# A change to a kernel

A Trainium2 kernel in raw Bass. Each change is traced through the code before it is run; then its result is given, and at the end why.

## The inputs

From the reference program:

~~~python
kernel_name = 'mk_decoder_preln_d2_seqx_r8_7ea5e7'
~~~

The reference program's inputs, by name, type and shape:

~~~text
x: float32 [32, 128, 128]
ctx_1024: float32 [32, 128, 128]
mask_1x1xSxS2_fk0: float32 [1, 1, 128, 128]
L0_attn_w_qkv: float32 [384, 128]
L0_attn_w_out: float32 [128, 128]
L0_xattn_Wo: float32 [128, 128]
L0_ffn_gate_kernel: float32 [128, 16]
L0_ffn_gate_bias: float32 [16]
L0_ffn_w_gate: float32 [16, 128, 64]
L0_ffn_w_up: float32 [16, 128, 64]
L0_ffn_w_down: float32 [16, 64, 128]
L0_ffn_sw_gate: float32 [128, 128]
L0_ffn_sw_up: float32 [128, 128]
L0_ffn_sw_down: float32 [128, 128]
L1_attn_Wq: float32 [128, 128]
L1_attn_Wk: float32 [128, 128]
L1_attn_Wv: float32 [128, 128]
L1_attn_Wo: float32 [128, 128]
L1_xattn_Wq: float32 [128, 128]
L1_xattn_Wk: float32 [128, 128]
L1_xattn_Wv: float32 [128, 128]
L1_xattn_Wo: float32 [128, 128]
L1_xattn_bo: float32 [128]
L1_ffn_gate: float32 [128, 8]
L1_ffn_experts_w1: float32 [8, 128, 512]
L1_ffn_experts_w2: float32 [8, 512, 128]
L1_ffn_experts_w3: float32 [8, 128, 512]
~~~

## The kernel

This version passes the check below. Parts that the changes do not touch are left out, as marked.

~~~python
from contextlib import ExitStack
import numpy as np
import concourse.bass as bass
from concourse import mybir
F32 = mybir.dt.float32
BF16 = mybir.dt.bfloat16
I32 = mybir.dt.int32
ALU = mybir.AluOpType
ACT = mybir.ActivationFunctionType
AX = mybir.AxisListType
B, S, D = 32, 128, 128
H, HD = 16, 8
GB = 4
# ... lines 14 to 19 stand in the diff
MASKED = -1e9
SLOTS = 6
STACK = SLOTS * HD
ONE_SIDE = (0, 0, 0, 1, 1, 2)
OTHER_SIDE = (0, 1, 2, 0, 1, 0)
PAIRS = H // 2
LN_EPS = 1e-5
DEN_EPS = 1e-8
E1, M1 = 16, 64
E2, M2 = 8, 512
C1 = E1 * M1 // 128
KEEP2 = 2
TOKENS = B * S
ROW = D + 2
DEST, WEIGHT = D, D + 1
REGION = TOKENS + S
TILES = TOKENS * KEEP2 // S + E2
GROUP_SENT = 16 * GB * KEEP2
QT = 4
TABLE_STEPS = 17
FAR = 65536.0
W1_LOADS = 21
SELF, CROSS, MOE, LINEAR, MASKX, ROUTE, ADD = range(7)
CHUNKS = {MOE: C1 + 1}
ATTN = (SELF, CROSS, LINEAR, MASKX)
STARTS = {"xupd": 1}
PARTS_AT = {
    SELF:   {0: (0, 1), 1: (2,), 2: (3,), 5: (5,)},
    CROSS:  {0: (0,), 1: (1,)},
    LINEAR: {0: (0, 1), 1: (2,), 2: (3,), 3: (4,), 5: (5,)},
    MASKX:  {0: (0,), 1: (1,), 2: (2,), 3: (3,), 5: (5,)},
}
PER_GROUP = {
# ... lines 53 to 59 left out
    "xTe":    (1, 0, 1, 1, 1, 1, 0),
    "ctx":    (0, 16, 0, 0, 16, 0, 0),
    "cT":     (0, 1, 0, 0, 1, 0, 0),
    "cTe":    (0, 0, 0, 0, 1, 0, 0),
    "q":      (1, 0, 0, 1, 1, 0, 0),
    "qe":     (1, 1, 0, 1, 1, 0, 0),
    "qf":     (0, 0, 0, 1, 0, 0, 0),
    "qr":     (1, 1, 0, 1, 1, 0, 0),
    "qp":     (2, 2, 0, 2, 2, 0, 0),
    "qst":    (96, 96, 0, 96, 96, 0, 0),
    "k":      (1, 0, 0, 1, 1, 0, 0),
    "ke":     (1, 1, 0, 1, 1, 0, 0),
    "kf":     (0, 0, 0, 1, 0, 0, 0),
    "kr":     (1, 1, 0, 1, 1, 0, 0),
    "kp":     (2, 2, 0, 2, 2, 0, 0),
    "kst":    (96, 96, 0, 96, 96, 0, 0),
    "phi":    (0, 0, 0, 4, 0, 0, 0),
    "v":      (1, 0, 0, 1, 1, 0, 0),
    "ve":     (1, 1, 0, 1, 1, 0, 0),
    "spread": (64, 64, 0, 64, 64, 0, 0),
# ... lines 80 to 86 stand in the diff
    "pte":    (UN, UN, 0, 0, UN, 0, 0),
    "pv":     (UN, UN, 0, UN, UN, 0, 0),
    "ot":     (GB, GB, 0, GB, GB, 0, 0),
    "oq":     (GB, GB, 0, GB, GB, 0, 0),
    "den":    (0, 0, 0, GB, 0, 0, 0),
    "rden":   (GB, GB, 0, GB, GB, 0, 0),
    "on":     (GB, GB, 0, GB, GB, 0, 0),
    "oT":     (1, 1, 0, 1, 1, 0, 0),
    "oTe":    (1, 1, 0, 1, 1, 0, 0),
    "y":      (1, 1, 0, 1, 1, 0, 0),
    "bias":   (0, 0, 0, 0, 1, 0, 0),
    "lg":     (0, 0, 1, 0, 0, 1, 0),
    "lge":    (0, 0, 0, 0, 0, 1, 0),
    "route":  (0, 0, 25, 0, 0, 18, 0),
    "rexp":   (0, 0, 1, 0, 0, 1, 0),
    "comb":   (0, 0, 1, 0, 0, 0, 0),
    "combT":  (0, 0, 1, 0, 0, 0, 0),
    "combTe": (0, 0, 1, 0, 0, 0, 0),
    "pay":    (0, 0, 0, 0, 0, 2, 0),
    "payw":   (0, 0, 0, 0, 0, 1, 0),
# ... lines 107 to 109 left out
    "back":   (0, 0, 0, 0, 0, 0, 32),
# ... lines 111 to 120 left out
def decoder(nc, x, ctx, mask, w_qkv, w_out, x0_wo, gate1, bias1, w_gate1, w_up1, w_down1, s_gate1,
            s_up1, s_down1, l_wq, l_wk, l_wv, l_wo, m_wq, m_wk, m_wv, m_wo, m_bo, gate2, e_w1, e_w2,
            e_w3, ident, causal, tri, sel1, before_t, starts, steps, dests, padding, out):
    with ExitStack() as stack:
        def sb(name, shape, dt=F32):
            return stack.enter_context(nc.sbuf_tensor(name, shape, dt))
        def ps(name, shape, dt=F32):
            return stack.enter_context(nc.psum_tensor(name, shape, dt))
        def semaphore(name):
            return stack.enter_context(nc.semaphore("s_" + name))
# ... lines 131 to 139 left out
        s_cT = semaphore("cT")
        s_cTe = semaphore("cTe")
        s_q = semaphore("q")
        s_qe = semaphore("qe")
        s_qf = semaphore("qf")
        s_qr = semaphore("qr")
        s_qp = semaphore("qp")
        s_qst = semaphore("qst")
        s_k = semaphore("k")
        s_ke = semaphore("ke")
        s_kf = semaphore("kf")
        s_kr = semaphore("kr")
        s_kp = semaphore("kp")
        s_kst = semaphore("kst")
        s_phi = semaphore("phi")
        s_v = semaphore("v")
        s_ve = semaphore("ve")
        s_spread = semaphore("spread")
        s_s = semaphore("s")
# ... lines 159 to 164 stand in the diff
        s_pte = semaphore("pte")
        s_pv = semaphore("pv")
        s_ot = semaphore("ot")
        s_oq = semaphore("oq")
        s_den = semaphore("den")
        s_rden = semaphore("rden")
        s_on = semaphore("on")
        s_oT = semaphore("oT")
        s_oTe = semaphore("oTe")
        s_y = semaphore("y")
        s_bias = semaphore("bias")
        s_lg = semaphore("lg")
        s_lge = semaphore("lge")
        s_route = semaphore("route")
        s_rexp = semaphore("rexp")
        s_comb = semaphore("comb")
        s_combT = semaphore("combT")
        s_combTe = semaphore("combTe")
        s_gate = semaphore("gate")
        s_up = semaphore("up")
# ... lines 185 to 196 left out
        s_back = semaphore("back")
# ... lines 198 to 212 left out
        def at(name, st, g, k):
            rate = PER_GROUP[name]
            value = STARTS.get(name, 0) + NG * sum(rate[:st]) + rate[st] * g + k
            return max(value, 0) if isinstance(value, int) else value
# ... lines 217 to 231 left out
        score = ps("score", [128, 2, UW])
        turned = ps("turned", [128, UW])
        front = ps("front", [128, GT])
        back = ps("back", [128, GT])
# ... lines 236 to 252 left out
        T = work[:, 0:4 * UW].rearrange("p (r c) -> p r c", r=4)
        PT = work[:, 4 * UW:6 * UW].rearrange("p (r c) -> p r c", r=2)
        OT = work[:, 6 * UW:7 * UW].rearrange("p (r c) -> p r c", r=2)
        O = work[:, 7 * UW:8 * UW].rearrange("p (r b c) -> p r b c", r=2, b=GB)
        OdT = work[:, 8 * UW:9 * UW].rearrange("p (r c) -> p r c", r=2)
        sg = work[:, 0:GT * 2].rearrange("p (r c) -> p r c", r=2)
        gu = work[:, GT * 2:GT * 4].rearrange("p (r c) -> p r c", r=2)
        hid = work[:, GT * 4:GT * 6].rearrange("p (r c) -> p r c", r=2)
        wide = work[:, GT * 6:GT * 10]
        wraw = sb("wraw", [128, 9, D])
        wT = sb("wT", [128, 9, D])
        wm = sb("wm", [128, 4, D])
        bo = sb("bo", [128, D])
        mneg = sb("mneg", [128, D])
        cm = sb("cm", [128, D])
        idf = sb("idf", [128, 128])
        idb = sb("idb", [128, 128], BF16)
        tr = sb("tr", [128, 16, 16])
        stats = sb("stats", [128, GB, 6])
        mv = sb("mv", [128, 2, GB, 2])
        veps = sb("veps", [128, GB])
        half = sb("half", [128, GB])
        rstd = sb("rstd", [128, 2, GB])
        negm = sb("negm", [128, 2, UH])
        shifts = sb("shifts", [128, 2, UH])
        den = sb("den", [128, H])
        rden = sb("rden", [128, H])
        sel = sb("sel1s", [128, C1, 128], BF16)
        gw = {MOE: sb("gw1", [128, E1]), ROUTE: sb("gw2", [128, E2])}
        earlier = sb("earlier", [128, 2, 128], BF16)
        start_r = sb("start_r", [128, E2])
        base = sb("base", [128, E2])
        step_r = sb("step_r", [128, 32 + TILES])
        dest = sb("dest", [128, B, KEEP2])
        chosen = sb("chosen", [128, 2, GB * E2], BF16)
        indexf = sb("indexf", [128, GB, KEEP2])
        index = sb("index", [128, 2, GB, KEEP2], I32)
        yindex = sb("yindex", [128, QT], I32)
        tl = sb("tl", [1, 8, TILES])
        table = sb("table", [1, 2 * TILES + E2], I32)
        bias_r = sb("bias_r", [128, E1])
        wg1 = sb("wg1", [128, E1 * M1 + 128])
        wu1 = sb("wu1", [128, E1 * M1 + 128])
        wd1 = sb("wd1", [128, C1 + 1, D])
        wg2 = heavy[:, 0:WE]
        wu2 = heavy[:, WE:2 * WE]
        wd2 = heavy[:, 2 * WE:3 * WE]
# ... lines 300 to 345 left out
        def _(sp):
# ... lines 347 to 355 left out
            sp.dma_start(bo[:, :], m_bo.rearrange("(a d) -> a d", a=1).broadcast_to([128, D])).then_inc(s_w1, 16)
            sp.dma_start(mneg[:, :], mask[0, 0]).then_inc(s_w1, 16)
            sp.dma_start(cm[:, :], causal).then_inc(s_w1, 16)
            sp.dma_start(tr[:, :, :], tri.rearrange("(a j) i -> a j i", a=1).broadcast_to([128, 16, 16])).then_inc(s_w1, 16)
            sp.dma_start(gw[MOE][:, :], gate1).then_inc(s_w1, 16)
            sp.dma_start(gw[ROUTE][:, :], gate2).then_inc(s_w1, 16)
            sp.dma_start(start_r[:, :], starts.rearrange("(a e) -> a e", a=1).broadcast_to([128, E2])).then_inc(s_w1, 16)
            sp.dma_start(base[:, :], starts.rearrange("(a e) -> a e", a=1).broadcast_to([128, E2])).then_inc(s_w1, 16)
            sp.dma_start(step_r[:, :], steps.rearrange("(a e) -> a e", a=1).broadcast_to([128, 32 + TILES])).then_inc(s_w1, 16)
            sp.dma_start(dest[:, :, :], dests).then_inc(s_w1, 16)
            sp.dma_start(routed[E2 * REGION:, :], padding[E2 * S:, :]).then_inc(s_pad, 16)
            sp.dma_start(bias_r[:, :], bias1.rearrange("(a d) -> a d", a=1).broadcast_to([128, E1])).then_inc(s_w1, 16)
# ... lines 368 to 373 left out
            def context(st, g, p):
                sp.wait_ge(s_cT, at("cT", st, g - 1, 0))
                settle(sp, "sp")
                if st == CROSS:
# ... lines 378 to 383 left out
            def slots(st, op, part):
                side = ONE_SIDE if op == (QRY if st == LINEAR else KEY) else OTHER_SIDE
                to = staged[op].rearrange("(h s d) t -> s h d t", s=SLOTS, d=HD)
                return [(to[i], parts[:, op, part, :]) for i in range(SLOTS) if side[i] == part]
            def stack_up(st, op, p):
                rows = staged[op].rearrange("(a i r) t -> i r a t", i=2, r=STACK)
                if op == (QRY if st == LINEAR else KEY):
# ... lines 391 to 430 left out
            def spreading(st, g, p):
                if st == CROSS:
# ... lines 433 to 438 left out
            for st in ATTN:
                if st in (CROSS, MASKX):
                    context(st, 0, 0)
                spreading(st, 0, 0)
                def body(g, p, first, last):
                    if not last:
                        if st in (CROSS, MASKX):
# ... lines 446 to 448 left out
            sp.wait_ge(s_s, at("s", MASKX, NG, 0))
# ... lines 450 to 469 left out
            def bring(g, p):
                sp.wait_ge(s_xupd, at("xupd", ADD, g - 1, 0))
                settle(sp, "sp")
                sp.wait_ge(s_back, at("back", ADD, g, 0))
# ... lines 474 to 490 left out
        def _(pool):
# ... lines 492 to 502 left out
            def values(st, g, p):
                pool.wait_ge(s_ctx, at("ctx", st, g, 16))
                pool.wait_ge(s_pv, at("pv", st, g - 1, 0))
                settle(pool, "pool")
                pool.tensor_copy(V[:, p, :, :, 0:HD], crow[:, p, :, :].rearrange("p b (h d) -> p b h d", d=HD)).then_inc(s_ve, 1)
            def query_parts(st, g):
                pool.wait_ge(s_qr, at("qr", st, g, 1))
                pool.wait_ge(s_qst, at("qst", st, g, 0))
                settle(pool, "pool")
                pool.tensor_copy(parts[:, QRY, 1, :], rest[:, QRY, :]).then_inc(s_qp, 1)
                pool.wait_ge(s_qp, at("qp", st, g, 1))
                pool.tensor_tensor(parts[:, QRY, 2, :], rest[:, QRY, :], parts[:, QRY, 1, :], ALU.subtract).then_inc(s_qp, 1)
            def key_parts(st, g):
                pool.wait_ge(s_kr, at("kr", st, g, 1))
                pool.wait_ge(s_kst, at("kst", st, g, 0))
                settle(pool, "pool")
                pool.tensor_copy(parts[:, KEY, 1, :], rest[:, KEY, :]).then_inc(s_kp, 1)
                pool.wait_ge(s_kp, at("kp", st, g, 1))
                pool.tensor_tensor(parts[:, KEY, 2, :], rest[:, KEY, :], parts[:, KEY, 1, :], ALU.subtract).then_inc(s_kp, 1)
            def operand_parts(st, g):
                if st == CROSS:
                    key_parts(st, g)
                    query_parts(st, g)
# ... lines 526 to 531 stand in the diff
                pool.wait_ge(s_payw, at("payw", ROUTE, g, 1))
                settle(pool, "pool")
                pool.wait_ge(s_index, at("index", ROUTE, g, 1))
                settle(pool, "pool")
                for b in range(GB):
                    for c in range(KEEP2):
                        pool.indirect_dma_start(out=routed, out_offset=bass.IndirectOffsetOnAxis(ap=index[:, p, b, c:c + 1], axis=0),
                                                in_=pay[:, p, b, c, :], in_offset=None).then_inc(s_sent[p], 16)
            for st in range(ADD):
                rsqrt(st, 0, 0)
                if st in ATTN:
                    operand_parts(st, 0)
                if st == CROSS:
                    values(st, 0, 0)
# ... lines 546 to 555 stand in the diff
            def send(t, q, first, last):
                pool.wait_ge(s_yw, 2 * (t + 1))
                settle(pool, "pool")
                pool.indirect_dma_start(out=outputs, out_offset=bass.IndirectOffsetOnAxis(ap=yindex[:, q:q + 1], axis=0),
                                        in_=t_y[:, q, :], in_offset=None).then_inc(s_ysent[q], 16)
            tiles(pool, send)
        @block.scalar
        def _(act):
            for n in range(3):
                act.wait_ge(s_wT, n + 1)
                act.activation(wT[:, 3 * n:3 * n + 3, :], front[:, 0:3 * D].rearrange("p (a b) -> p a b", a=3), ACT.Copy).then_inc(s_wTe, 1)
            def features():
                act.activation(phi_e[:, :], front[:, :], ACT.Exp).then_inc(s_phi, 1)
                act.activation(phi_r[:, :], front[:, :], ACT.Relu).then_inc(s_phi, 1)
            def first_query_part(st, g, rows):
                act.wait_ge(s_qst, at("qst", st, g, 0))
                act.activation(parts[:, QRY, 0, :], rows, ACT.Copy).then_inc(s_qe, 1)
            def first_key_part(st, g, rows):
                act.wait_ge(s_kst, at("kst", st, g, 0))
                act.activation(parts[:, KEY, 0, :], rows, ACT.Copy).then_inc(s_ke, 1)
            def front_part(st, g, p, k):
                if k == 0 and st == MASKX:
                    act.wait_ge(s_cT, at("cT", st, g, 1))
                    act.activation(cT[:, p, :], front[:, :], ACT.Copy).then_inc(s_cTe, 1)
                if k == 0 and st == CROSS:
                    act.wait_ge(s_cT, at("cT", st, g, 1))
                    first_key_part(st, g, front[:, :])
                if k == 1:
                    act.wait_ge(s_xT, at("xT", st, g, 1))
                    if st == CROSS:
                        first_query_part(st, g, front[:, :])
                    else:
                        act.activation(xT[:, p, :], front[:, :], ACT.Copy).then_inc(s_xTe, 1)
                if k == 2 and st in (SELF, MASKX):
                    act.wait_ge(s_q, at("q", st, g, 1))
                    first_query_part(st, g, front[:, :])
                if k == 2 and st == LINEAR:
                    act.wait_ge(s_q, at("q", st, g, 1))
                    act.wait_ge(s_kf, at("kf", st, g, 0))
                    features()
                if k == 3 and st in (SELF, MASKX):
                    act.wait_ge(s_k, at("k", st, g, 1))
                    first_key_part(st, g, front[:, :])
                if k == 3 and st == LINEAR:
                    act.wait_ge(s_k, at("k", st, g, 1))
                    act.wait_ge(s_qf, at("qf", st, g, 1))
                    features()
                    first_query_part(st, g, src[:, p, :])
                if k == 4 and st == LINEAR:
                    act.wait_ge(s_kf, at("kf", st, g, 1))
                    first_key_part(st, g, dense[:, p, :])
# ... lines 607 to 624 stand in the diff
            def copy_out(st, g, b):
# ... lines 626 to 642 stand in the diff
                    for k in PARTS_AT[st].get(t, ()):
                        front_part(st, g + 1, 1 - p, k)
                if t == 4 and not first:
                    act.wait_ge(s_oT, at("oT", st, g - 1, 1))
                    act.activation(OdT[:, 1 - p, :], front[:, :], ACT.Copy).then_inc(s_oTe, 1)
            def attention(st):
                for k in range(6):
                    front_part(st, 0, 0, k)
                def body(g, p, first, last):
                    for t in range(UN):
                        slot(st, g, p, t, first, last, False)
                groups(act, body)
                for t in range(5):
                    slot(st, NG, NG % 2, t, False, True, True)
            def experts(st):
                def routing(g, p, k):
                    if k == 0:
                        act.wait_ge(s_xT, at("xT", st, g, 1))
                        act.activation(xT[:, p, :], front[:, :], ACT.Copy).then_inc(s_xTe, 1)
                    if k == 1:
                        n = GB * NE[st]
                        act.wait_ge(s_lg, at("lg", st, g, 1))
                        act.activation(lr[:, 0, 0:n], front[:, 0:n], ACT.Exp, scale=-1.0).then_inc(s_rexp, 1)
# ... lines 666 to 671 left out
                def body(g, p, first, last):
                    for c in range(CHUNKS[st]):
# ... lines 674 to 678 left out
                        act.activation(sg[:, c % 2, :], score[:, 0, (c % 2) * GT:(c % 2 + 1) * GT], ACT.Silu).then_inc(s_silu, 1)
                groups(act, body)
            def route():
                st = ROUTE
                def fill(g, p):
# ... lines 684 to 686 left out
                    act.activation(pay[:, p, :, :, 0:D], xn[:, p, :, :].unsqueeze(2).broadcast_to([128, GB, KEEP2, D]), ACT.Copy).then_inc(s_pay, 1)
# ... lines 688 to 693 left out
                def body(g, p, first, last):
                    n = GB * E2
                    act.wait_ge(s_route, at("route", st, g, 2))
                    act.activation(lr[:, 3, 0:n], lr[:, 2, 0:n], ACT.Exp).then_inc(s_rexp, 1)
# ... lines 698 to 701 left out
            def routed_experts():
# ... lines 703 to 705 left out
                def body(t, q, first, last):
# ... lines 707 to 710 left out
                    act.activation(t_sg[:, p, :], score[:, 0, p * M2:(p + 1) * M2], ACT.Silu).then_inc(s_tsilu, 1)
# ... lines 712 to 715 left out
            attention(SELF)
            attention(CROSS)
            experts(MOE)
            attention(LINEAR)
            attention(MASKX)
# ... lines 721 to 723 left out
        def _(pe):
# ... lines 725 to 739 left out
            def front_free(st, g):
                if st != CROSS:
# ... lines 742 to 745 left out
            def front_part(st, g, p, k, tail):
                own = st in (SELF, LINEAR)
                if k == 0:
                    front_free(st, g)
                    if st in (CROSS, MASKX):
# ... lines 751 to 754 left out
                if k == 1:
                    if st == MASKX:
                        pe.wait_ge(s_cTe, at("cTe", st, g, 1))
                    if st == CROSS:
                        pe.wait_ge(s_kr, at("kr", st, g, 1))
                    transposed_x(st, g, p)
                if k == 2 and st != CROSS:
                    pe.wait_ge(s_xTe, at("xTe", st, g, 1))
                    w = {SELF: wT[:, WQ, :], LINEAR: wT[:, LQ, :], MASKX: wm[:, MQ, :]}[st]
                    pe.matmul(front[:, :], w, xT[:, p, :], start=True, stop=True).then_inc(s_q, 1)
                if k == 3 and st != CROSS:
                    if st == LINEAR:
                        pe.wait_ge(s_phi, at("phi", st, g, 2))
                    else:
                        pe.wait_ge(s_qr, at("qr", st, g, 1))
                    w = {SELF: wT[:, WK, :], LINEAR: wT[:, LK, :], MASKX: wm[:, MK, :]}[st]
                    pe.matmul(front[:, :], w, (xT if own else cT)[:, p, :], start=True, stop=True).then_inc(s_k, 1)
                if k == 5 and st != CROSS:
                    if st == LINEAR:
                        pe.wait_ge(s_phi, at("phi", st, g, 4))
                    else:
                        pe.wait_ge(s_kr, at("kr", st, g, 1))
                    if tail:
                        pe.wait_ge(s_oTe, at("oTe", st, g - 2, 1))
                    w = {SELF: wT[:, WV, :], LINEAR: wT[:, LV, :], MASKX: wm[:, MV, :]}[st]
                    for b in range(GB):
                        m = pe.matmul(front[:, b * D:(b + 1) * D], (xT if own else cT)[:, p, b * S:(b + 1) * S], w, start=True, stop=True)
                    m.then_inc(s_v, 1)
            def scores(st, g, p, t):
                if t == 0:
# ... lines 785 to 794 stand in the diff
                    a = UH // 2 * u + q
# ... lines 796 to 801 stand in the diff
                    m = pe.transpose(turned[:, h * S:(h + 1) * S], T[:, t % 4, h * S:(h + 1) * S], idf[:, :])
                m.then_inc(s_pt, 1)
            def weigh(st, g, p, t):
                b, u = t // 2, t % 2
                if st == LINEAR:
                    pe.wait_ge(s_t, at("t", st, g, t + 1))
                else:
                    pe.wait_ge(s_pte, at("pte", st, g, t + 1))
                if t == 0:
                    pe.wait_ge(s_ve, at("ve", st, g, 1))
                if u == 0:
                    pe.wait_ge(s_on, at("on", st, g, b))
                for i in range(UH):
                    h = UH * u + i
                    j, s = h % 4, h // 4
                    mov = T[:, t % 4, i * S:(i + 1) * S] if st == LINEAR else PT[:, t % 2, i * S:(i + 1) * S]
                    m = pe.matmul(back[32 * j:32 * j + HD + 1, s * S:(s + 1) * S], V[:, p, b, h, :], mov, start=True, stop=True)
                m.then_inc(s_pv, 1)
            def token_rows(st, g, b):
                pe.wait_ge(s_ot, at("ot", st, g, b + 1))
                for s in range(4):
                    m = pe.transpose(back[:, s * 128:(s + 1) * 128], OT[:, b % 2, s * S:(s + 1) * S], idf[:, :])
                m.then_inc(s_oq, 1)
            def out_rows(st, g, p, others):
                pe.wait_ge(s_on, at("on", st, g, GB))
                if others:
                    if st == CROSS:
                        pe.wait_ge(s_qr, at("qr", st, g + 2, 1))
                    elif st == LINEAR:
# ... lines 831 to 837 left out
            def project(st, g, p, others):
                pe.wait_ge(s_oTe, at("oTe", st, g, 1))
                if others and st != CROSS:
                    pe.wait_ge(s_ve, at("ve", st, g + 2, 1))
                w = {SELF: wT[:, WOUT, :], CROSS: wT[:, XWO, :], LINEAR: wT[:, LO, :], MASKX: wm[:, MO, :]}[st]
# ... lines 843 to 845 left out
            def slot(st, g, p, t, first, last, flush):
                if not flush:
                    scores(st, g, p, t)
                if t % 2 == 1:
                    if t >= 5 and not flush:
                        token_rows(st, g, (t - 5) // 2)
                    elif t < 5 and not first:
                        token_rows(st, g - 1, (t + UN - 5) // 2)
                if st != LINEAR:
                    if t >= 2:
                        if not flush:
                            turn(st, g, t - 2)
                    elif not first:
                        turn(st, g - 1, t + UN - 2)
                if not last and not flush:
# ... lines 861 to 866 left out
                if t >= 3:
                    if not flush:
                        weigh(st, g, p, t - 3)
                elif not first:
                    weigh(st, g - 1, 1 - p, t + UN - 3)
            def attention(st):
                if st > 0:
                    pe.wait_ge(s_xupd, at("xupd", st, 0, 0))
                if st == MASKX:
# ... lines 876 to 878 left out
                def body(g, p, first, last):
                    for t in range(UN):
# ... lines 881 to 884 left out
            def experts(st):
# ... lines 886 to 900 left out
                def chunk(g, p, c):
# ... lines 902 to 904 left out
                    pe.matmul(score[:, 0, (c % 2) * GT:(c % 2 + 1) * GT], wg1[:, cols], xT[:, p, :], start=True, stop=True).then_inc(s_gate, 1)
                    pe.wait_ge(s_gu, at("gu", st, pg, pc + 1))
                    pe.matmul(score[:, 1, (c % 2) * GT:(c % 2 + 1) * GT], wu1[:, cols], xT[:, p, :], start=True, stop=True).then_inc(s_up, 1)
# ... lines 908 to 912 left out
                def down(g, c):
# ... lines 914 to 921 left out
                    for b in range(GB):
                        m = pe.matmul(back[:, b * D:(b + 1) * D], rows[:, c % 2, b * S:(b + 1) * S], wd1[:, c, :],
# ... lines 924 to 942 left out
            def route():
                st = ROUTE
                def logits(g, p):
                    pe.wait_ge(s_xTe, at("xTe", st, g, 1))
                    for b in range(GB):
                        m = pe.matmul(back[:, b * E2:(b + 1) * E2], xT[:, p, b * S:(b + 1) * S], gw[st][:, :], start=True, stop=True)
                    m.then_inc(s_lg, 1)
                def places(g, p):
                    pe.wait_ge(s_chosen, at("chosen", st, g, 1))
                    ch = chosen[:, p, :].rearrange("p (b e) -> p b e", b=GB)
                    for b in range(GB + 1):
                        if b < GB:
                            m = pe.matmul(score[:, 0, b * E2:(b + 1) * E2], earlier[:, 0, :], ch[:, b, :], start=True, stop=(b == 0))
                        for a in range(b):
                            m = pe.matmul(score[:, 0, b * E2:(b + 1) * E2], earlier[:, 1, :], ch[:, a, :], start=(b == GB and a == 0), stop=(a == b - 1))
# ... lines 958 to 966 left out
            def routed_experts():
# ... lines 968 to 979 left out
                def down(t, p, col):
# ... lines 981 to 983 left out
                    for c in range(M2 // 128):
                        m = pe.matmul(back[:, 0:D], t_hT[:, p, c * 128:(c + 1) * 128], wd2[:, bass.ds(col + c * D, D)],
# ... lines 986 to 992 left out
                def body(t, q, first, last):
# ... lines 994 to 998 left out
                    pe.matmul(score[:, 0, p * M2:(p + 1) * M2], xT[:, p, 0:S], wg2[:, bass.ds(col, M2)], start=True, stop=True).then_inc(s_tg, 1)
# ... lines 1000 to 1005 left out
                    pe.matmul(score[:, 1, p * M2:(p + 1) * M2], xT[:, p, 0:S], wu2[:, bass.ds(col, M2)], start=True, stop=True).then_inc(s_tu, 1)
# ... lines 1007 to 1011 left out
            attention(SELF)
            attention(CROSS)
            experts(MOE)
            attention(LINEAR)
            attention(MASKX)
# ... lines 1017 to 1019 left out
        def _(dve):
            dve.memset(heavy[:, 0:2 * WE], 0.0).then_inc(s_zero, 1)
            dve.memset(back[:, :], 0.0).then_inc(s_zero, 1)
# ... lines 1023 to 1026 left out
            def statistics(st, g, p):
                if st > SELF:
# ... lines 1029 to 1039 left out
                dve.tensor_scalar(veps[:, :], mv[:, p, :, 1], LN_EPS, None, ALU.add).then_inc(s_veps, 1)
            def normalise(st, g, p):
                dve.wait_ge(s_rstd, at("rstd", st, g, 1))
                xg = rows(g)
                for b in range(GB):
                    dve.tensor_scalar(xn[:, p, b, :], xg[:, b, :], mv[:, p, b, 0:1], rstd[:, p, b:b + 1], ALU.subtract, ALU.mult).then_inc(s_xn, 1)
# ... lines 1046 to 1053 left out
            def front_part(st, g, p, k):
                if k == 0 and st == CROSS:
                    key_rest(st, g, front[:, :])
                if k == 1 and st == CROSS:
                    query_rest(st, g, front[:, :])
                if k == 2 and st in (SELF, MASKX):
                    query_rest(st, g, front[:, :])
                if k == 3 and st in (SELF, MASKX):
                    key_rest(st, g, front[:, :])
                if k == 2 and st == LINEAR:
                    dve.wait_ge(s_phi, at("phi", st, g, 2))
                    dve.scalar_tensor_tensor(src[:, p, :], phi_e[:, :], 1.0, phi_r[:, :], ALU.min, ALU.add).then_inc(s_qf, 1)
                if k == 3 and st == LINEAR:
                    dve.wait_ge(s_phi, at("phi", st, g, 4))
                    dve.scalar_tensor_tensor(dense[:, p, :], phi_e[:, :], 1.0, phi_r[:, :], ALU.min, ALU.add).then_inc(s_kf, 1)
                    query_rest(st, g, src[:, p, :])
                if k == 4 and st == LINEAR:
                    key_rest(st, g, dense[:, p, :])
            def scores(st, g, t, between):
                dve.wait_ge(s_s, at("s", st, g, t + 1))
                sv = score[:, t % 2, :].rearrange("p (h k) -> p h k", h=UH)
                tv = T[:, t % 4, :].rearrange("p (h k) -> p h k", h=UH)
                nm = negm[:, t % 2, :]
                if st == LINEAR:
                    dve.tensor_tensor(tv, sv, cm[:, :].unsqueeze(1).broadcast_to([128, UH, S]), ALU.mult).then_inc(s_t, 1)
                    between()
                elif st == MASKX:
# ... lines 1081 to 1097 stand in the diff
                d = ov[:, :, HD]
                if st == LINEAR:
                    dve.tensor_scalar(den[:, :], d, DEN_EPS, None, ALU.add).then_inc(s_den, 1)
                    dve.wait_ge(s_den, at("den", st, g, b + 1))
                    d = den[:, :]
                dve.reciprocal(rden[:, :], d).then_inc(s_rden, 1)
                dve.wait_ge(s_rden, at("rden", st, g, b + 1))
                dve.tensor_tensor(O[:, p, b, :].rearrange("p (h d) -> p h d", d=HD), ov[:, :, 0:HD],
                                  rden[:, :].unsqueeze(2).broadcast_to([128, H, HD]), ALU.mult).then_inc(s_on, 1)
            def residual(st, g):
                xg = rows(g)
                if st == MASKX:
                    dve.tensor_tensor(xg, xg, bo[:, :].unsqueeze(1).broadcast_to([128, GB, D]), ALU.add).then_inc(s_bias, 1)
                    dve.wait_ge(s_bias, at("bias", st, g, 1))
                dve.wait_ge(s_y, at("y", st, g, 1))
                dve.tensor_tensor(xg, front[:, :].rearrange("p (b d) -> p b d", b=GB), xg, ALU.add).then_inc(s_xupd, 1)
            def slot(st, g, p, t, first, last, flush):
                def between():
                    if t == 0 and not flush and not last:
                        normalise(st, g + 1, 1 - p)
                    if t % 2 == 1:
                        if t >= 5 and not flush:
                            divide(st, g, p, (t - 5) // 2)
                        elif t < 5 and not first:
                            divide(st, g - 1, 1 - p, (t + UN - 5) // 2)
# ... lines 1123 to 1133 stand in the diff
                    if t == 0 and not last:
                        statistics(st, g + 1, 1 - p)
                    scores(st, g, t, between)
                if t == 6 and not first:
                    residual(st, g - 1)
            def attention(st):
                if st == MASKX:
                    dve.tensor_scalar(mneg[:, :], mneg[:, :], -1.0, 1.0, ALU.mult, ALU.add).then_inc(s_mneg, 1)
                    dve.wait_ge(s_mneg, 1)
                    dve.tensor_scalar(mneg[:, :], mneg[:, :], MASKED, None, ALU.mult).then_inc(s_mneg, 1)
                    dve.wait_ge(s_mneg, 2)
                statistics(st, 0, 0)
                normalise(st, 0, 0)
                for k in range(5):
                    front_part(st, 0, 0, k)
                if st == SELF:
                    dve.wait_ge(s_x1, 16)
                def body(g, p, first, last):
                    for t in range(UN):
                        slot(st, g, p, t, first, last, False)
# ... lines 1154 to 1156 left out
            def ranks(st, g, k, val, m, out_i):
# ... lines 1158 to 1165 left out
                comp = v3.unsqueeze(2).broadcast_to(shape)
                cand = v3.unsqueeze(3).broadcast_to(shape)
                av = a.rearrange("p (b j i) -> p b j i", b=GB, j=m)
                bv = bq.rearrange("p (b j i) -> p b j i", b=GB, j=m)
                left = tr[:, 0:m, 0:m].unsqueeze(1).broadcast_to(shape)
                dve.tensor_tensor(av, comp, cand, ALU.is_equal).then_inc(s_route, 1)
                step(g, k + 2, dve.tensor_tensor(bv, comp, cand, ALU.is_gt))
                step(g, k + 3, dve.tensor_tensor(av, av, left, ALU.mult))
                step(g, k + 4, dve.tensor_tensor(a, a, bq, ALU.add))
                step(g, k + 5, dve.tensor_reduce(lr[:, out_i, 0:GB * m], a.rearrange("p (c i) -> p c i", i=m), AX.X, ALU.add))
                step(g, k + 6, dve.tensor_scalar(lr[:, out_i, 0:GB * m], lr[:, out_i, 0:GB * m], float(keep), None, ALU.is_lt))
            def experts(st):
# ... lines 1178 to 1194 left out
                def route_moe(g, k):
                    if k == 0:
                        dve.wait_ge(s_rexp, at("rexp", st, g, 1))
                        step(g, 1, dve.tensor_scalar(small(1), small(0), 1.0, None, ALU.add))
                        step(g, 2, dve.reciprocal(small(2), small(1)))
                        step(g, 3, dve.tensor_tensor(by_row(small(3)), by_row(small(2)), bias_r[:, :].unsqueeze(1).broadcast_to([128, GB, E1]), ALU.add))
                        a = small(3).rearrange("p (c i) -> p c i", i=4)
                        pr = wide[:, 0:6 * 16].rearrange("p (c i) -> p c i", i=6)
                        dve.tensor_tensor(pr[:, :, 0:3], a[:, :, 0:3], a[:, :, 1:4], ALU.add).then_inc(s_route, 1)
                        dve.tensor_tensor(pr[:, :, 3:5], a[:, :, 0:2], a[:, :, 2:4], ALU.add).then_inc(s_route, 1)
                        step(g, 6, dve.tensor_tensor(pr[:, :, 5:6], a[:, :, 0:1], a[:, :, 3:4], ALU.add))
                        step(g, 7, dve.tensor_reduce(lr[:, 4, 0:16], pr, AX.X, ALU.max))
                    if k == 1:
                        ranks(st, g, 7, lr[:, 4, 0:16], 4, 5)
                        step(g, 14, dve.tensor_tensor(small(6).rearrange("p (c i) -> p c i", i=4), small(3).rearrange("p (c i) -> p c i", i=4),
                                                      lr[:, 5, 0:16].unsqueeze(2).broadcast_to([128, 16, 4]), ALU.mult))
                    if k == 2:
                        ranks(st, g, 14, small(6), 16, 7)
                    if k == 3:
                        step(g, 21, dve.tensor_tensor(small(8), small(6), small(7), ALU.mult))
                        weights(g, 21, 2.5, 1e-20)
                def weights(g, k, scale, eps):
                    dve.tensor_reduce(lr[:, 9, 0:GB], by_row(small(8)), AX.X, ALU.add).then_inc(s_wsum, 1)
                    dve.wait_ge(s_wsum, at("wsum", st, g, 1))
                    dve.tensor_scalar(lr[:, 10, 0:GB], lr[:, 9, 0:GB], eps, None, ALU.add).then_inc(s_wsum, 1)
# ... lines 1220 to 1222 left out
                    dve.tensor_tensor(by_row(small(13)), by_row(small(8)), lr[:, 11, 0:GB].unsqueeze(2).broadcast_to([128, GB, ne]), ALU.mult).then_inc(s_wsum, 1)
                    dve.wait_ge(s_wsum, at("wsum", st, g, 4))
                    dve.tensor_scalar(small(8), small(13), scale, None, ALU.mult).then_inc(s_wsum, 1)
# ... lines 1226 to 1238 left out
                def chunk(g, c):
# ... lines 1240 to 1242 left out
                    dve.tensor_tensor(gu[:, b, :], score[:, 1, b * GT:(b + 1) * GT], sg[:, b, :], ALU.mult).then_inc(s_gu, 1)
                    if c < C1:
                        dve.wait_ge(s_cw, at("cw", st, g, c + 1))
                        dve.wait_ge(s_gu, at("gu", st, g, c + 1))
                        dve.tensor_tensor(hid[:, b, :], turned[:, b * GT:(b + 1) * GT], gu[:, b, :], ALU.mult).then_inc(s_h, 1)
# ... lines 1248 to 1254 left out
                def added(g):
                    xg = rows(g)
                    dve.wait_ge(s_down, at("down", st, g, n))
                    dve.tensor_tensor(xg, back[:, :].rearrange("p (b d) -> p b d", b=GB), xg, ALU.add).then_inc(s_xupd, 1)
                groups(dve, body)
                added(NG - 1)
            def route():
# ... lines 1262 to 1273 left out
                def body(g, p, first, last):
# ... lines 1275 to 1277 left out
                    dve.tensor_copy(small(0), back[:, 0:w]).then_inc(s_lge, 1)
                    dve.wait_ge(s_lge, at("lge", st, g, 1))
                    step(g, 1, dve.tensor_reduce(lr[:, 1, 0:GB], by_row(small(0)), AX.X, ALU.max))
                    step(g, 2, dve.tensor_tensor(by_row(small(2)), by_row(small(0)), lr[:, 1, 0:GB].unsqueeze(2).broadcast_to([128, GB, E2]), ALU.subtract))
# ... lines 1282 to 1286 left out
                    step(g, 9, dve.tensor_tensor(small(8), small(3), small(7), ALU.mult))
                    dve.tensor_reduce(lr[:, 9, 0:GB], by_row(small(8)), AX.X, ALU.add).then_inc(s_wsum, 1)
# ... lines 1289 to 1291 left out
                    dve.tensor_tensor(by_row(small(13)), by_row(small(8)), lr[:, 10, 0:GB].unsqueeze(2).broadcast_to([128, GB, E2]), ALU.mult).then_inc(s_wsum, 1)
                    dve.wait_ge(s_wsum, at("wsum", st, g, 3))
                    dve.wait_ge(s_place, at("place", st, g, 1))
                    step(g, 10, dve.tensor_tensor(by_row(small(4)), by_row(score[:, 0, 0:w]), base[:, :].unsqueeze(1).broadcast_to([128, GB, E2]), ALU.add))
                    step(g, 11, dve.tensor_tensor(base[:, :], score[:, 0, w:w + E2], base[:, :], ALU.add))
                    step(g, 12, dve.tensor_tensor(small(5), small(4), small(7), ALU.mult))
                    step(g, 13, dve.tensor_reduce(indexf[:, :, 1], by_row(small(5)), AX.X, ALU.max))
                    step(g, 14, dve.scalar_tensor_tensor(small(6), small(7), -FAR, small(4), ALU.mult, ALU.add))
                    step(g, 15, dve.tensor_reduce(lr[:, 11, 0:GB], by_row(small(6)), AX.X, ALU.min))
                    step(g, 16, dve.tensor_scalar(indexf[:, :, 0], lr[:, 11, 0:GB], FAR, None, ALU.add))
                    both = wide[:, 0:KEEP2 * w].rearrange("p (b c e) -> p b c e", b=GB, c=KEEP2)
                    shape = [128, GB, KEEP2, E2]
                    step(g, 17, dve.tensor_tensor(both, by_row(small(5)).unsqueeze(2).broadcast_to(shape), indexf[:, :, :].unsqueeze(3).broadcast_to(shape), ALU.is_equal))
                    step(g, 18, dve.tensor_tensor(both, both, by_row(small(13)).unsqueeze(2).broadcast_to(shape), ALU.mult))
                    if not isinstance(g, int) or g >= 2:
                        dve.wait_ge(s_sent[p], sent_before(g, p))
                    dve.tensor_reduce(pay[:, p, :, :, WEIGHT], both, AX.X, ALU.add).then_inc(s_payw, 1)
                    dve.tensor_copy(index[:, p, :, :], indexf[:, :, :]).then_inc(s_index, 1)
                groups(dve, body)
            def tabulate():
# ... lines 1312 to 1320 left out
                step(2, dve.tensor_tensor(over, tokens.unsqueeze(2).broadcast_to([1, E2, 32]), step_r[0:1, 0:32].unsqueeze(1).broadcast_to([1, E2, 32]), ALU.is_gt))
                step(3, dve.tensor_reduce(full, over, AX.X, ALU.add))
                square = wide[0:1, 0:E2 * E2].rearrange("p (e k) -> p e k", e=E2)
                step(4, dve.tensor_tensor(square, tr[0:1, 0:E2, 0:E2], full.unsqueeze(1).broadcast_to([1, E2, E2]), ALU.mult))
                step(5, dve.tensor_reduce(cover, square, AX.X, ALU.add))
                step(6, dve.tensor_tensor(end, cover, full, ALU.add))
                step(7, dve.tensor_scalar(end, end, float(S), None, ALU.mult))
# ... lines 1328 to 1330 left out
                step(8, dve.tensor_tensor(past, nth.unsqueeze(2).broadcast_to(shape), end.unsqueeze(1).broadcast_to(shape), ALU.is_ge))
                step(9, dve.tensor_reduce(expert, past, AX.X, ALU.add))
                step(10, dve.tensor_tensor(past, past, full.unsqueeze(1).broadcast_to(shape), ALU.mult))
                step(11, dve.tensor_reduce(skipped, past, AX.X, ALU.add))
                step(12, dve.scalar_tensor_tensor(row, skipped, -float(S), nth, ALU.mult, ALU.add))
                step(13, dve.scalar_tensor_tensor(row, expert, float(REGION), row, ALU.mult, ALU.add))
                step(14, dve.tensor_scalar(col, expert, float(E2 - 1), float(M2), ALU.min, ALU.mult))
# ... lines 1338 to 1340 left out
            def routed_experts():
# ... lines 1342 to 1344 left out
                def weighted(t, q):
# ... lines 1346 to 1348 left out
                    dve.tensor_scalar(t_y[:, q, :], back[:, 0:D], t_rows[:, q, WEIGHT:WEIGHT + 1], None, ALU.mult).then_inc(s_yw, 1)
                    dve.tensor_copy(yindex[:, q:q + 1], t_rows[:, q, DEST:DEST + 1]).then_inc(s_yw, 1)
                copy_rows(0, 0)
                def body(t, q, first, last):
# ... lines 1353 to 1361 left out
                    dve.tensor_tensor(t_hid[:, p, :], score[:, 1, p * M2:(p + 1) * M2], t_sg[:, p, :], ALU.mult).then_inc(s_thid, 1)
# ... lines 1363 to 1366 left out
            def add():
                def body(g, p, first, last):
                    xg = rows(g)
                    dve.wait_ge(s_back, at("back", ADD, g, 32))
                    dve.tensor_tensor(xg, y_first[:, p, :, :], xg, ALU.add).then_inc(s_half, 1)
                    dve.wait_ge(s_half, at("half", ADD, g, 1))
                    dve.tensor_tensor(xg, y_second[:, p, :, :], xg, ALU.add).then_inc(s_xupd, 1)
                groups(dve, body)
            attention(SELF)
            attention(CROSS)
            experts(MOE)
            attention(LINEAR)
            attention(MASKX)
# ... lines 1380 to 1382 left out
            add()
# ... lines 1384 to 1419 left out
~~~

## The check

Each version is built for the chip and then run in the instruction-level simulator with its race detector on. The run must end, and the outputs must be finite and agree with the reference within bounds. A version can fail by a data race, a semaphore race, a deadlock, NaN or inf, wrong values, a read of memory that it has not written, or a refusal by the build. The simulator fills memory that was never written with NaN and refuses most reads of bytes that still belong to an earlier tile. The race detector takes semaphore waits and drains, with what follows from them, as order. Queue order serves between TensorE's matmuls and transposes, except in the row-tile case below; on another engine it does not order a compute instruction's write after an earlier compute instruction's read, whatever the distance. It also counts as data races, when nothing orders them, two engines on one PSUM bank and 32-partition quadrant, reads included; two matmuls from different row tiles of one tiling mode into one bank and quadrant; and two Pool instructions in which different Q7 cores both read or both write the same 16 partitions, the cores being counted from each operand's start partition. A wait on an engine's compute instruction covers its earlier compute instructions. Most reads of SBUF or PSUM bytes last written under another tensor's name are refused, padding included.

## Change 1, to the kernel above

~~~diff
--- before.py
+++ after.py
@@ -14,6 +14,7 @@
 NG = B // GB
 GT = GB * S
 UH = 8
+UE = 6
 UN = GB * H // UH
 UW = UH * S
 SCALE = float(1.0 / np.sqrt(np.float32(HD)))
@@ -80,7 +81,8 @@
     "s":      (UN, UN, 0, UN, UN, 0, 0),
     "sm":     (0, 0, 0, 0, UN, 0, 0),
     "negm":   (UN, UN, 0, 0, UN, 0, 0),
-    "t":      (0, 0, 0, UN, 0, 0, 0),
+    "t":      (UN, UN, 0, UN, UN, 0, 0),
+    "eb":     (UN, UN, 0, 0, UN, 0, 0),
     "shift":  (UN, UN, 0, 0, 0, 0, 0),
     "e":      (UN, UN, 0, 0, UN, 0, 0),
     "pt":     (UN, UN, 0, 0, UN, 0, 0),
@@ -159,6 +161,7 @@
         s_sm = semaphore("sm")
         s_negm = semaphore("negm")
         s_t = semaphore("t")
+        s_eb = semaphore("eb")
         s_shift = semaphore("shift")
         s_e = semaphore("e")
         s_pt = semaphore("pt")
@@ -526,6 +529,10 @@
                 else:
                     query_parts(st, g)
                     key_parts(st, g)
+            def shift(st, g, t):
+                pool.wait_ge(s_negm, at("negm", st, g, t + 1))
+                tv = T[:, t % 4, 0:UE * S].rearrange("p (h k) -> p h k", h=UE)
+                pool.tensor_tensor(tv, tv, negm[:, t % 2, 0:UE].unsqueeze(2).broadcast_to([128, UE, S]), ALU.add).then_inc(s_t, 1)
             def scatter(g, p):
                 pool.wait_ge(s_pay, at("pay", ROUTE, g, 2))
                 settle(pool, "pool")
@@ -546,10 +553,17 @@
                 def body(g, p, first, last):
                     if not last:
                         rsqrt(st, g + 1, 1 - p)
-                        if st in ATTN:
+                        if st in (SELF, CROSS, LINEAR):
                             operand_parts(st, g + 1)
                         if st == CROSS:
                             values(st, g + 1, 1 - p)
+                    if st == MASKX:
+                        for t in range(UN):
+                            shift(st, g, t)
+                            if t == 2 and not last:
+                                query_parts(st, g + 1)
+                            if t == 4 and not last:
+                                key_parts(st, g + 1)
                     if st == ROUTE:
                         scatter(g, p)
                 groups(pool, body)
@@ -607,18 +621,22 @@
                 if k == 5 and st != CROSS:
                     act.wait_ge(s_v, at("v", st, g, 1))
                     act.activation(V[:, p, :, :, 0:HD], front[:, :].rearrange("p (b h d) -> p b h d", b=GB, d=HD), ACT.Copy).then_inc(s_ve, 1)
-            def exponential(st, g, t):
+            def shifted_exponential(st, g, t):
                 if st == MASKX:
                     act.wait_ge(s_negm, at("negm", st, g, t + 1))
-                    for i in range(UH):
-                        tv = T[:, t % 4, i * S:(i + 1) * S]
-                        m = act.activation(tv, tv, ACT.Exp, bias=negm[:, t % 2, i:i + 1])
                 else:
                     act.wait_ge(s_shift, at("shift", st, g, t + 1))
-                    for i in range(UH):
-                        m = act.activation(T[:, t % 4, i * S:(i + 1) * S], score[:, t % 2, i * S:(i + 1) * S], ACT.Exp,
-                                           bias=shifts[:, t % 2, i:i + 1], scale=SCALE)
-                m.then_inc(s_e, 1)
+                for i in range(UE, UH):
+                    tv = T[:, t % 4, i * S:(i + 1) * S]
+                    if st == MASKX:
+                        m = act.activation(tv, tv, ACT.Exp, bias=negm[:, t % 2, i:i + 1])
+                    else:
+                        m = act.activation(tv, score[:, t % 2, i * S:(i + 1) * S], ACT.Exp, bias=shifts[:, t % 2, i:i + 1], scale=SCALE)
+                m.then_inc(s_eb, 1)
+            def exponential(st, g, t):
+                act.wait_ge(s_t, at("t", st, g, t + 1))
+                tv = T[:, t % 4, 0:UE * S]
+                act.activation(tv, tv, ACT.Exp, scale=1.0 if st == MASKX else SCALE).then_inc(s_e, 1)
             def copy_turned(st, g, t):
                 act.wait_ge(s_pt, at("pt", st, g, t + 1))
                 act.activation(PT[:, t % 2, :], turned[:, :], ACT.Copy).then_inc(s_pte, 1)
@@ -626,17 +644,21 @@
                 act.wait_ge(s_pv, at("pv", st, g, 2 * b + 2))
                 act.activation(OT[:, b % 2, :], back[:, :], ACT.Copy).then_inc(s_ot, 1)
             def slot(st, g, p, t, first, last, flush):
+                if st in (SELF, CROSS) and not flush:
+                    shifted_exponential(st, g, t)
                 if st != LINEAR:
                     if t >= 2:
                         if not flush:
                             copy_turned(st, g, t - 2)
                     elif not first:
                         copy_turned(st, g - 1, t + UN - 2)
-                if t % 2 == 0 and st in (LINEAR, MASKX):
+                if t % 2 == 0:
                     if t >= 4 and not flush:
                         copy_out(st, g, (t - 4) // 2)
                     elif t < 4 and not first:
                         copy_out(st, g - 1, (t + UN - 4) // 2)
+                if st == MASKX and not flush:
+                    shifted_exponential(st, g, t)
                 if st != LINEAR and not flush:
                     exponential(st, g, t)
                 if not last and not flush:
@@ -785,10 +807,10 @@
                     pe.wait_ge(s_spread, at("spread", st, g, 64))
                 if st == MASKX:
                     pe.wait_ge(s_sm, at("sm", st, g, t - 1))
-                elif st == LINEAR:
+                else:
                     pe.wait_ge(s_t, at("t", st, g, t - 1))
-                else:
-                    pe.wait_ge(s_e, at("e", st, g, t - 1))
+                if st in (SELF, CROSS):
+                    pe.wait_ge(s_eb, at("eb", st, g, t - 1))
                 b, u = t // 2, t % 2
                 cols = slice(b * S, (b + 1) * S)
                 for q in range(UH // 2):
@@ -796,6 +818,7 @@
                     m = pe.matmul(score[:, t % 2, q * 2 * S:(q + 1) * 2 * S], stacked[:, p, a, cols], spread[:, p, a, :, cols], start=True, stop=True)
                 m.then_inc(s_s, 1)
             def turn(st, g, t):
+                pe.wait_ge(s_eb, at("eb", st, g, t + 1))
                 pe.wait_ge(s_e, at("e", st, g, t + 1))
                 pe.wait_ge(s_pte, at("pte", st, g, t))
                 for h in range(UH):
@@ -1081,17 +1104,16 @@
                     dve.scalar_tensor_tensor(tv, sv, SCALE, mneg[:, :].unsqueeze(1).broadcast_to([128, UH, S]), ALU.mult, ALU.add).then_inc(s_sm, 1)
                     between()
                     dve.wait_ge(s_sm, at("sm", st, g, t + 1))
-                    dve.wait_ge(s_e, at("e", st, g, t - 1))
+                    dve.wait_ge(s_t, at("t", st, g, t - 1))
+                    dve.wait_ge(s_eb, at("eb", st, g, t - 1))
                     dve.tensor_reduce(nm, tv, AX.X, ALU.max, negate=True).then_inc(s_negm, 1)
                 else:
                     dve.tensor_reduce(nm, sv, AX.X, ALU.max, negate=True).then_inc(s_negm, 1)
-                    dve.wait_ge(s_e, at("e", st, g, t - 1))
+                    dve.wait_ge(s_eb, at("eb", st, g, t - 1))
                     dve.wait_ge(s_negm, at("negm", st, g, t + 1))
-                    dve.tensor_scalar(shifts[:, t % 2, :], nm, SCALE, None, ALU.mult).then_inc(s_shift, 1)
+                    dve.tensor_scalar(shifts[:, t % 2, UE:UH], nm[:, UE:UH], SCALE, None, ALU.mult).then_inc(s_shift, 1)
                     between()
-            def copy_out(st, g, b):
-                dve.wait_ge(s_pv, at("pv", st, g, 2 * b + 2))
-                dve.tensor_copy(OT[:, b % 2, :], back[:, :]).then_inc(s_ot, 1)
+                    dve.tensor_tensor(tv[:, 0:UE, :], sv[:, 0:UE, :], nm[:, 0:UE].unsqueeze(2).broadcast_to([128, UE, S]), ALU.add).then_inc(s_t, 1)
             def divide(st, g, p, b):
                 dve.wait_ge(s_oq, at("oq", st, g, b + 1))
                 ov = back[:, :].rearrange("p (h r) -> p h r", h=H)
@@ -1123,11 +1145,6 @@
                     if t > 0 and not flush and not last:
                         for k in PARTS_AT[st].get(t - 1, ()):
                             front_part(st, g + 1, 1 - p, k)
-                    if t % 2 == 0 and st in (SELF, CROSS):
-                        if t >= 4 and not flush:
-                            copy_out(st, g, (t - 4) // 2)
-                        elif t < 4 and not first:
-                            copy_out(st, g - 1, (t + UN - 4) // 2)
                 if flush:
                     between()
                 else:
~~~

### Trace

1. Hunks in diff order.
- `UE = 6` is added.
- `PER_GROUP`: `"t"` becomes UN in SELF, CROSS, LINEAR and MASKX. `"eb"` is new: UN in SELF, CROSS and MASKX.
- Semaphore `s_eb` is added.
- Pool: `shift` adds `negm` to T heads 0..5 and increments `s_t`. In MASKX the loop runs it eight times per group, with `query_parts` after t=2 and `key_parts` after t=4.
- ACT: `shifted_exponential` handles heads 6 and 7, from `score` (SELF, CROSS) or T (MASKX), and increments `s_eb`. `exponential` is one activation over T heads 0..5, increments `s_e`. `copy_out` now runs on ACT for every attention stage.
- PE: `scores` waits on `s_t` and `s_eb`; `turn` waits on `s_eb` and `s_e`.
- DVE: `scores` waits on `s_t`/`s_eb`, writes `shifts[:, t % 2, 6:8]`, and after `between()` adds `nm` to `score` heads 0..5 into T. The DVE `copy_out` and its calls go.

2. Sizes. UN = 4*16/8 = 8 and UW = 1024. `score` is 2*1024 fp32, 8 KiB or four banks; `turned` is two banks, `front` one, `back` one. These total 16 KiB, the whole PSUM partition, and every size is a multiple of 2 KiB, so each tensor starts on a bank. For each parity, heads 0..3 (columns 0..511) fill one bank and heads 4..7 (columns 512..1023) the next.

3. Counts. LINEAR increments `s_t` once per slot on DVE, SELF and CROSS once in the new `tensor_tensor`, MASKX once in Pool's `shift`: UN each. `s_eb` rises once per slot on the last activation. Both agree with the table. In MASKX Pool takes `s_t` over from DVE. Its first increment follows `pool.wait_ge(s_negm, ...)`, an increment DVE makes after its LINEAR ones. No stray increment meets a wait.

4. Are T slots reused safely? In SELF, CROSS and MASKX `T[:, t % 4]` was last read by `turn(t-4)` at PE slot t-2, in LINEAR by `weigh(t-4)` at PE slot t-1, both ahead of `scores(t)`. DVE starts at `dve.wait_ge(s_s, at("s", st, g, t + 1))`, and a wait on a TensorE instruction covers earlier ones. ACT reaches its T writes through `s_shift` or `s_negm`, behind the same wait. This closes.

5. Is `nm` reused safely? In SELF, `tensor_reduce` of t+2 rewrites `negm[:, t % 2]`, read by the DVE `tensor_tensor` of t. The path is `s_t` to t+1, PE `scores(t+2)` waiting `at("t", st, g, t - 1)` with its own t, then `s_s`. That gives order. In MASKX DVE waits `s_t` and `s_eb` at t-1, covering the Pool and ACT readers. `shifts` is guarded by the `s_eb` wait at t-1. Closed.

6. Does Pool in MASKX stall? After t=2, `query_parts(g+1)` needs `s_qr`. DVE makes it in slot 3's `between()`, since `PARTS_AT[MASKX]` has 2:(2,). That call stands before DVE's slot-3 `s_t` wait, which asks only two shifts of the group. `key_parts` after t=4 needs part 3, made in DVE slot 4. Neither closes a cycle. The Pool add uses SBUF fp32 operands only, so GpSimd meets no PSUM operand.

7. Does ACT's `copy_out` stall in SELF? At slot 4, b=0, it needs `s_pv` = 2 from `weigh(1)`, in PE slot 4. That needs `s_pte` = 2, from ACT slot 3. PE's `turn(2)` before it needs `s_e` and `s_eb` = 3, from ACT slot 2. At slot 0 of a later group, PE's front part needs `normalise` in DVE slot 0, which does not wait for ACT's `exponential(0)`. At DVE slot 5, `divide(0)` needs `token_rows(0)`, which needs the ACT slot-4 copy. No cycle appears in the printed lines. `back` is handed over by `s_pv`, `s_ot`, `s_oq` and `s_on`.

8. Do DVE and ACT meet in `score` in SELF? Take g=0, t=0. DVE issues the reduce over all heads, then `dve.tensor_scalar(shifts[:, t % 2, UE:UH], ...).then_inc(s_shift, 1)`. This releases ACT: `act.wait_ge(s_shift, at("shift", st, g, t + 1))`. ACT then reads `score[:, 0, 768:896]` and `score[:, 0, 896:1024]`, both in the second bank of this parity.
DVE continues through `between()`, which at t=0 calls `normalise(st, g + 1, ...)`, waiting on `s_rstd` from Pool. It then runs `dve.tensor_tensor(tv[:, 0:UE, :], sv[:, 0:UE, :], ...)`, reading columns 0..767. Columns 512..767 (heads 4 and 5) are in that same second bank, and both engines use all 128 partitions.

9. Does anything order those reads? For ACT first, DVE would need `s_eb` at 1. Its only such wait is `at("eb", st, g, t - 1)`, clamped to 0 at t=0 and in general covering just slot t-2. For DVE first, ACT would need `s_t` at 1. That wait stands in `exponential`, after `shifted_exponential`. `normalise` waits on Pool's `rstd`, fed by statistics rather than by ACT's exponentials. PE adds nothing before `turn(0)` and `scores(2)`. The pair is unordered.

10. Middle trip, t=4: the columns are the same in parity 0. `between()` looks up SELF's parts at t-1=3, for which the table has no entry, and t is even, so no `divide` runs. It is empty, and the DVE add follows the shift directly. At t=7 it runs `divide(1)`, whose `s_oq` comes from an ACT copy of slot 6, before ACT's slot-7 exponentials. Still no order.

11. Is disjoint data enough? The Trainium skill's PSUM page says a collision is by bank and 32-partition quadrant: ScalarE-read with VectorE-read raises it, even at disjoint columns. The check counts reads as well. The question of step 8 therefore ends in a conflict.

12. MASKX for comparison: ACT and Pool work on T in SBUF, disjoint heads 6..7 and 0..5, after DVE's `s_negm`. `score` is read by DVE only, and `s_sm` guards its reuse. It is clean.

13. Weighing. Counts, slot reuse and waits for progress hold in the printed lines. The one fault is the split at head 6 inside a bank whose boundary is at head 4. It arises in the first SELF slot and repeats in every SELF and CROSS slot, with no semaphore between the two reads. The forecast is a reported data race, a PSUM bank conflict between VectorE and ScalarE on `score`.

Verdict before the run: it fails with a data race (chance of passing: 4 in 100).

### Result

The version failed with a data race.

~~~text
PsumBankConflict: PSUM bank conflict (core 0): Activation READ(score) and the earlier DVE READ(score) both use PSUM bank 1, partitions 0-31, and nothing orders them: the earlier instruction is DVE instruction #33 and engine Activation is only synchronized with DVE instructions through #28.
Prior Instruction I-9853 : DVE TensorTensor out=[dt.float32@work_set:[[9216, 128], [1, 768]]] in=[dt.float32@score_set:[[2048, 128], [1, 768]], dt.float32@negm_set:[[16, 128], [1, 6], [0, 128]]] op=AluOpType.add  update:S[s_t]++1
Current Instruction I-2193 : ACT Activation wait:S[s_shift]>=1 out=[dt.float32@work_set+768:[[9216, 128], [1, 128]]] in=[dt.float32@score_set+768:[[2048, 128], [1, 128]], dt.float32@shifts_set+6:[[16, 128], [1, 1]], 0.3535533845424652, 0] func=ActivationFunctionType.Exp 
~~~

## Trying a fix

Steps 8 and 9 found this fault: I-9853 is the DVE add over `[1, 768]`, I-2193 is ACT's head-6 exponential at `score_set+768`, and bank 1 is parity 0's upper half. `UE = 6` set it off; the split must fall on column 512.

~~~diff
--- before.py
+++ after.py
@@ -15,5 +15,5 @@
 GT = GB * S
 UH = 8
-UE = 6
+UE = 4
 UN = GB * H // UH
 UW = UH * S
~~~

With four heads, DVE's add reads columns 0..511 and ACT's exponentials read 512..1023: separate banks in both parities, in SELF and CROSS alike. The earlier reduce stays ordered by `s_shift`, and `scores` still waits for both readers. Every slice uses `UE`, and no increment count or allocation changes. The remaining risk is a second fault hidden behind this early stop, perhaps in MASKX's Pool shift or in left-out lines; a pass is likely. Chance of passing: 87 in 100.

The patched version passed the check.

The pass confirms that a split on the bank boundary removes the conflict, and shows no second fault; the patched version was not run on a chip. It cures the fault with no added wait, and ACT and DVE may still overlap. It gives up two heads of the grouped exponential and, in MASKX, of Pool's share. "must fall on column 512" is too strong: an `s_t` wait in `shifted_exponential` for SELF and CROSS could also order the reads.

## Why change 1 failed

The deciding rule is in the check text: two engines on one PSUM bank and quadrant must be ordered, reads included.

In SELF and CROSS of the kernel before the change, ACT read all eight heads of the slot's `score` after `s_shift`, and DVE read those banks again only two slots later, behind the `s_e` wait in `scores` and then `s_s`.

A chip would be harmed if the reads overlap in time. The Trainium skill's PSUM page measured ScalarE-read with VectorE-read, disjoint columns included: an error status and mostly wrong data (this kernel: not run).

The trace in hindsight. The forecast was right, and steps 2, 8 and 9 decided it. The message names only the first pair; the repeat in every SELF and CROSS slot (step 13) rests on reading the code. The pass of the patched version, which keeps every wait and the order of the calls, supports steps 3 to 7 and 12 on counts, reuse, progress and MASKX, and step 13's "one fault" as far as the check reaches. Step 11 named the right rule of the skill page.

To carry over. When work on one PSUM tile is split between two engines, compare the split column with the 512-fp32 bank boundaries, and require the two accesses, reads included, to be ordered by waits, directly or through other engines, wherever they share a bank and quadrant.
